# A change to a kernel

A Trainium2 kernel in raw Bass. Each change is traced through the code before it is run; then its result is given, and at the end why.

## The inputs

The reference program's inputs, by name, type and shape:

~~~text
L0_attn_states: float32 [4, 1024, 256]
L0_attn_Wq: float32 [256, 1024]
L0_attn_bq: float32 [1024]
L0_attn_Wk: float32 [256, 1024]
L0_attn_bk: float32 [1024]
L0_attn_Wv: float32 [256, 1024]
L0_attn_bv: float32 [1024]
L0_attn_Wo: float32 [1024, 256]
L0_attn_bo: float32 [256]
L0_ffn_wqkv: float32 [2, 256, 1536]
L0_ffn_q_scale: float32 [2, 64]
L0_ffn_k_scale: float32 [2, 64]
L0_ffn_wo: float32 [2, 512, 256]
L0_ffn_ln_g: float32 [2, 256]
L0_ffn_ln_b: float32 [2, 256]
L0_ffn_w1: float32 [2, 256, 1364]
L0_ffn_b1: float32 [2, 1364]
L0_ffn_w2: float32 [2, 682, 256]
L0_ffn_b2: float32 [2, 256]
L0_c: float32 [4, 256]
L0_wmod: float32 [256, 1536]
~~~

## The kernel

This version passes the check below. Parts that the changes do not touch are left out, as marked.

~~~python
import numpy as np
import concourse.bass as bass
from concourse import mybir
from contextlib import ExitStack
F32 = mybir.dt.float32
F32R = mybir.dt.float32r
F16 = mybir.dt.float16
ALU = mybir.AluOpType
ACT = mybir.ActivationFunctionType
AX = mybir.AxisListType
ds = bass.ds
P = 128
B, S, D = 4, 1024, 256
KT = D // P
NT = B * S // P
TB = S // P
H, DH = 16, 64
HP = H // 2
CH = 512
NC = S // CH
# ... lines 21 to 24 left out
VW = 2 * DH + 2
MASKED = -1.0e30
CREDIT = 4
def at(n):
    return n + CREDIT
def hold(eng, tick, *waits):
    for sem, value in waits:
        eng.wait_ge(sem, value)
    eng.sem_inc(tick, 1)
def f32(ap):
    return ap.bitcast(F32)
class Allocator:
    def __init__(self, nc, ctx):
        self.nc, self.ctx = nc, ctx
    def sb(self, name, shape, dt=F32):
        return self.ctx.enter_context(self.nc.sbuf_tensor(name, shape, dt))
    def ps(self, name, shape, dt=F32):
        return self.ctx.enter_context(self.nc.psum_tensor(name, shape, dt))
    def sems(self, prefix, names):
        return [self.ctx.enter_context(self.nc.semaphore(prefix + n)) for n in names.split()]
def three_products(pe, out, w_hi, w_lo, x_hi, x_lo, first, last):
    pe.matmul(out, w_hi, x_hi, start=first, stop=False, skip_group_check=True)
    pe.matmul(out, w_hi, x_lo, start=False, stop=False, skip_group_check=True)
    return pe.matmul(out, w_lo, x_hi, start=False, stop=last, skip_group_check=True)
def variance_steps(dve, chain, n, st, mean2, tmp, var, var_ready):
    dve.tensor_tensor(tmp[:, 0, :], st[:, :, 1], st[:, :, 4], ALU.subtract).then_inc(chain, 1)
# ... lines 51 to 58 left out
def phase_modulation_and_norm1(nc, io, scr, keep):
    with ExitStack() as ctx:
# ... lines 61 to 73 left out
        hi = a.sb("n1_hi", [P, NC, KT, CH], F32R)
        lo = a.sb("n1_lo", [P, NC, KT, CH], F32R)
# ... lines 76 to 83 left out
        out_hi = a.sems("n1_", "out_hi0 out_hi1")
        out_lo = a.sems("n1_", "out_lo0 out_lo1")
        with nc.Block() as block:
            @block.sync
            def _(sp):
# ... lines 89 to 96 left out
                with sp.Fori(0, B) as b:
                    for c in range(NC):
                        cols = slice(c * CH, (c + 1) * CH)
                        sp.wait_ge(hi_done, at(b * NC + c + 1))
                        sp.dma_start(scr["hT_hi"][b, :, :, cols], f32(hi[:, c])).then_inc(out_hi[c], 16)
                        sp.wait_ge(lo_done, at(b * NC + c + 1))
                        sp.dma_start(scr["hT_lo"][b, :, :, cols], f32(lo[:, c])).then_inc(out_lo[c], 16)
# ... lines 104 to 127 left out
            def _(dve):
# ... lines 129 to 188 left out
                with dve.Fori(0, B) as b:
                    for c in range(NC):
                        dve.wait_ge(hi_done, at(b * NC + c + 1))
                        dve.wait_ge(out_lo[c], 16 * b + 16)
                        dve.tensor_tensor(lo[:, c], full[:, c], f32(hi[:, c]), ALU.subtract).then_inc(lo_done, 1)
# ... lines 194 to 225 left out
V_, Q_, K_ = range(3)
# ... lines 227 to 232 left out
def phase_attention(nc, io, scr, keep):
    with ExitStack() as ctx:
# ... lines 235 to 243 left out
        w_hi = a.sb("at_w_hi", [P, 3, KT, P], F32R)
        w_lo = a.sb("at_w_lo", [P, 3, KT, P], F32R)
        stage = a.sb("at_stage", [P, 2, CH])
        qk = [[[a.sb(f"at_{n}{i}{part}", [P, S], F16) for part in ("hi", "lo")] for n in "qk"] for i in range(2)]
        vT = [a.sb(f"at_vT_{part}", [P, S], F16) for part in ("hi", "lo")]
# ... lines 249 to 260 left out
        ps_s = [a.ps(f"at_ps_s{i}", [P, 2, CH]) for i in range(2)]
# ... lines 262 to 274 left out
        with nc.Block() as block:
            @block.sync
            def _(sp):
                def load_hT(b):
                    for part, name in enumerate(("hT_hi", "hT_lo")):
                        sp.dma_start(f32(hT[:, b % 2, part]), scr[name][b % B]).then_inc(ld_hT, 16)
# ... lines 281 to 305 left out
            def _(pool):
                pool.sem_inc(pj_lo, CREDIT)
                pool.memset(shift[:], SCORE_SHIFT).then_inc(const_done, 1)
                for i in range(2):
                    pool.memset(v[i][:, :, :, DH:DH + 2], 1.0).then_inc(const_done, 1)
                def split_projection(base, i, dst):
                    w, c = PROJ[i]
                    cols = slice(c * CH, (c + 1) * CH)
                    hi, lo = vT if w == V_ else qk[dst][w - 1]
                    hold(pool, tick, (pj_hi, at(base + i + 1)))
                    pool.tensor_tensor(lo[:, cols], stage[:, i % 2, :], hi[:, cols], ALU.subtract).then_inc(pj_lo, 1)
# ... lines 317 to 324 left out
            def _(dve):
                for s in (p_hi_done, p_lo_done, wl_done, r_done, cx_done, vt_lo, ct_lo, yg_done, x1_done):
                    dve.sem_inc(s, CREDIT)
                def split_weights(n):
                    dve.wait_ge(wh_done, at(n + 1))
                    dve.tensor_tensor(w_lo[:], w_raw[:], f32(w_hi[:]), ALU.subtract).then_inc(wl_done, 1)
                def low_values(n, dst):
                    dve.wait_ge(vt_mm, 2 * n + 2)
                    dve.tensor_copy(v[dst][:, :, :, DH + 2:VW], ps_m16[0]).then_inc(vt_lo, 1)
                def normalise(n, count):
                    dve.wait_ge(pv_done, at(count))
                    dve.reciprocal(rsum[:], o_view()[:, :, :, DH]).then_inc(r_done, 1)
                    dve.wait_ge(r_done, at(n + 1))
                    dve.tensor_tensor(ctx_tok[:].rearrange("p t h d -> p h t d"), o_view()[:, :, :, 0:DH],
                                      rsum[:].unsqueeze(3).broadcast_to([P, 2, CT, DH]), ALU.mult).then_inc(cx_done, 1)
                def low_context(n, hp, c):
                    dve.wait_ge(ct_hi, at(n + 1))
                    cols = slice(c * CH, (c + 1) * CH)
                    dve.tensor_tensor(cT_lo[:, hp, cols], ps_m[c][:], f32(cT_hi[:, hp, cols]), ALU.subtract).then_inc(ct_lo, 1)
# ... lines 344 to 349 left out
                dve.tensor_tensor(wo_lo[:], xio[:], f32(wo_hi[:]), ALU.subtract).then_inc(wo_done, 1)
                with dve.Fori(0, B) as b:
                    with dve.Fori(0, HP // 2) as j:
                        for par in range(2):
                            hp = j * 2 + par
                            it = b * HP + hp
                            for u, (qc, kt) in enumerate(UNITS):
# ... lines 357 to 363 left out
                                dve.tensor_tensor(p_lo[u % 2][:, :, off:], probs[u % 2][:, :, off:],
                                                  p_hi[u % 2][:, :, off:], ALU.subtract).then_inc(p_lo_done, 1)
# ... lines 366 to 372 left out
                    for c in range(NC):
# ... lines 374 to 381 left out
                        dve.tensor_tensor(xio[:, tiles, :], xio[:, tiles, :],
                                          (ps_s[1], ps_o)[c][:].rearrange("p h (t d) -> p (h t) d", d=D), ALU.add).then_inc(x1_done, 1)
            @block.scalar
            def _(act):
                for s in (exp_done, pj_full, pj_hi, vt_hi, ct_hi, y_done, wh_done):
                    act.sem_inc(s, CREDIT)
                def split_weights(n):
                    hold(act, tick, (ld_w, 48 * n + 48), (pj_mm, at(NPJ * n)))
                    act.activation(w_hi[:], w_raw[:], ACT.Copy).then_inc(wh_done, 1)
                def project(base, i, hp, dst):
# ... lines 392 to 394 left out
                    hi = vT[0] if w == V_ else qk[dst][w - 1][0]
                    act.activation(hi[:, c * CH:(c + 1) * CH], ps_m[i % 2][:], ACT.Tanh,
                                   bias=bias[:, w, ds(hp, 1)]).then_inc(pj_hi, 1)
                def high_values(n, dst):
                    act.wait_ge(vt_mm, 2 * n + 1)
                    act.activation(v[dst][:, :, :, 0:DH], ps_m16[1], ACT.Copy).then_inc(vt_hi, 1)
                def high_context(n, hp, c):
                    hold(act, tick, (ct_mm, n + 1))
                    act.activation(cT_hi[:, hp, c * CH:(c + 1) * CH], ps_m[c][:], ACT.Copy).then_inc(ct_hi, 1)
# ... lines 404 to 411 left out
                act.activation(wo_hi[:], xio[:], ACT.Copy).then_inc(wo_done, 1)
                with act.Fori(0, B) as b:
# ... lines 414 to 431 left out
                    for c in range(NC):
                        for m in range(KT):
# ... lines 434 to 436 left out
                            act.activation(y[:, m, :], (ps_s[1], ps_o)[c][:, m, :], ACT.Tanh, bias=bo[:, m:m + 1]).then_inc(y_done, 1)
            @block.tensor
            def _(pe):
# ... lines 440 to 448 left out
                def values(part, base):
                    pe.wait_ge(pj_lo if part else pj_hi, at(base + NC))
# ... lines 451 to 454 left out
                def scores(par, u):
# ... lines 456 to 467 left out
                    if diagonal:
                        for h in range(2):
                            step = pe.matmul(ps_s[u % 2][:, h, off:off + P], ident16[:], causal[:], start=False, stop=True,
                                             skip_group_check=True)
                    step.then_inc(sc_done, 1)
                def value_products(par, u):
                    qc, kt = UNITS[u]
                    first = max(0, kt - qc * CT)
                    for h in range(2):
                        ones_hi, lo = v[par][:, kt, h, 0:DH + 1], v[par][:, kt, h, DH + 2:VW]
# ... lines 478 to 576 left out
def phase_output(nc, io, scr, keep):
    with ExitStack() as ctx:
# ... lines 579 to 583 left out
        with nc.Block() as block:
# ... lines 585 to 595 left out
            def _(dve):
                for b in range(B):
                    part = h[:, b * TB:(b + 1) * TB, :]
                    gb = modB[:, b, 2 * D:3 * D].unsqueeze(1).broadcast_to([P, TB, D])
                    dve.tensor_tensor(part, part, gb, ALU.mult).then_inc(gated, 1)
                for b in range(B):
                    if b not in POOL_BATCHES:
                        part = h[:, b * TB:(b + 1) * TB, :]
                        dve.wait_ge(gated, b + 1)
                        dve.wait_ge(ld[b], 16)
                        dve.tensor_tensor(part, part, x1[:, b * TB:(b + 1) * TB, :], ALU.add).then_inc(added, 1)
            @block.gpsimd
            def _(pool):
                for b in POOL_BATCHES:
                    part = h[:, b * TB:(b + 1) * TB, :]
                    pool.wait_ge(gated, b + 1)
                    pool.wait_ge(ld[b], 16)
                    pool.tensor_tensor(part, part, x1[:, b * TB:(b + 1) * TB, :], ALU.add).then_inc(added_pool, 1)
L = 2
LH = 8
LP = LH // 2
INNER = LH * DH
# ... lines 618 to 623 left out
def phase_layers(nc, io, scr, keep):
    with ExitStack() as ctx:
        a = Allocator(nc, ctx)
        x, ident, modB = keep["stream"], keep["ident"], keep["modB"]
# ... lines 628 to 634 stand in the diff
        b1 = a.sb("ly_b1", [P, 2 * HT])
        b2 = a.sb("ly_b2", [P, D])
# ... lines 637 to 641 left out
        sq = a.sb("ly_sq", [P, 2, INNER])
# ... lines 643 to 645 left out
        kn = a.sb("ly_kn", [P, INNER])
        xs = a.sb("ly_xs", [P, 2, D])
        ra = a.sb("ly_rope_a", [P, 2, INNER])
        rt = a.sb("ly_rope_t", [P, 2, INNER])
# ... lines 650 to 652 left out
        sums = a.sb("ly_sums", [P, 2, LH])
        rsum = a.sb("ly_rsum", [P, LH])
# ... lines 655 to 671 stand in the diff
        uT, o = cut(o, 2, HT, CH)
        assert o <= 9232
# ... lines 674 to 679 left out
        gl = pr[:].rearrange("p a b c -> p a (b c)")
        uf = rt
# ... lines 682 to 693 stand in the diff
        col0 = flat[:, 10 * NT:15 * NT].rearrange("p (c n) -> p c n", c=5)
        ld_x1 = [a.sems("ly_", f"ld_x1_{b}")[0] for b in range(B)]
        n0_bn, n0_chain, n0_var, n0_std, n0_norm, n0_xn, n0_scaled, n0_first, n0_added = a.sems(
            "ly_n0_", "bn chain var std norm xn scaled first added")
# ... lines 698 to 713 stand in the diff
        def after(eng, name, n):
            eng.wait_ge(s[name], at(n))
        def nth(l, t):
            return l * NT + t
        def nth_rotated(l, t):
            return l * (NT + 1) + t
# ... lines 720 to 725 left out
        def nth_scores(l, t, j):
            return l * (LP * NT + 2) + LP * t + j
        def nth_norm(l, c):
            return l * (NCH + 1) + c
        with nc.Block() as block:
            @block.sync
            def _(sp):
# ... lines 733 to 737 left out
                with sp.Fori(0, L) as l:
                    hold(sp, s["tick"], (s["w_lo_done"], at(4 * l)))
                    hold(sp, s["tick"], (s["rope_q"], at(4 * l)))
                    sp.dma_start(raw[:, qkv_cols].rearrange("p (k n) -> p k n", k=KT),
                                 io["ffn_wqkv"][l].rearrange("(k p) n -> p k n", p=P)).then_inc(s["ld_attn"], 16)
                    sp.dma_start(raw[:, KT * 3 * INNER:A_COLS].rearrange("p (k n) -> p k n", k=LP),
                                 io["ffn_wo"][l].rearrange("(k p) n -> p k n", p=P)).then_inc(s["ld_attn"], 16)
                    sp.dma_start(raw[:, A_COLS:A_COLS + T_COLS], io["rope"]).then_inc(s["ld_attn"], 16)
                    sp.dma_start(rows[:], io["qk_rows"][l].partition_broadcast(P)).then_inc(s["ld_attn"], 16)
# ... lines 747 to 752 stand in the diff
                                 io["w2"][l].rearrange("(k p) n -> p k n", p=P)).then_inc(s["ld_ffn"], 16)
                    sp.dma_start(lncol[:], io["ln_col"][l]).then_inc(s["ld_ffn"], 16)
                    sp.dma_start(b1[:], io["b1_col"][l]).then_inc(s["ld_ffn"], 16)
                    sp.dma_start(b2[:], io["ffn_b2"][l].partition_broadcast(P)).then_inc(s["ld_ffn"], 16)
                    with sp.Fori(0, B) as b:
                        hold(sp, s["tick"], (s["xa_done"], at(l * NT + b * TB + TB)))
# ... lines 759 to 762 left out
            def _(pool):
                start(pool, POOL_SEMS)
# ... lines 765 to 776 stand in the diff
                                       modB[:, b, 0:D].unsqueeze(1).broadcast_to([P, TB, D]), ALU.add).then_inc(n0_added, 1)
                pool.wait_ge(n0_first, 1)
                pool.wait_ge(n0_added, B - 1)
                def carry_over(l, t, par, w):
                    n = nth_transposed(l, t)
                    hold(pool, s["tick"], (s["qkv_mm"], at(3 * nth_projected(l, t) - 3)), (s["ca_out"], at(n)))
                    pool.tensor_copy(hT[:, par, :, 1, 0], f32(carry[:, :, ds(w, 1)]).rearrange("p a b -> p (a b)")).then_inc(s["ca_in"], 1)
                    hold(pool, s["tick"], (s["h_lo"], at(n + 1)))
                    pool.tensor_copy(carry[:, :, ds(w + 1, 1)].rearrange("p a b -> p (a b)"), f32(hT[:, par, :, 1, P])).then_inc(s["ca_out"], 1)
                def stage_tile(par, tile):
                    pool.tensor_copy(xs[:, par, :], x[:, tile, :]).then_inc(s["xs_done"], 1)
                def inverse_norms(l, t, par, extra=0):
                    n = nth_rotated(l, t)
                    hold(pool, s["tick"], (s["fl_done"], at(2 * nth_projected(l, t) + 2)), (s["kn_done"], at(n)),
                         (s["ex_done"], at(LP * (nth(l, t) - 1) + extra)))
                    pool.tensor_tensor(rk[:], norm2[:, 1, 1, :], expo[:], ALU.pow).then_inc(s["pw_done"], 1)
                    pool.tensor_tensor(rq[:, par, :], norm2[:, 0, 1, :], expo[:], ALU.pow).then_inc(s["pw_done"], 1)
                def add_rotated(l, t, i):
                    hold(pool, s["tick"], (s["ra_done"], at(6 * nth_rotated(l, t) + 3 * i + 3)))
                    pool.tensor_tensor(ra[:, i, :], ra[:, i, :], rt[:, i, :], ALU.add).then_inc(s["add_done"], 1)
                def inverse_deviation(l, c):
                    n = nth_norm(l, c)
                    hold(pool, s["tick"], (s["vr"], at(n + 1)), (s["nr"], at(n)))
                    pool.tensor_tensor(nrm[:, 1, :], nrm[:, 0, :], expo[:, 0:CT], ALU.pow).then_inc(s["pw2"], 1)
                with pool.Fori(0, L) as l:
# ... lines 802 to 807 stand in the diff
                    add_rotated(l, 0, 0)
                    add_rotated(l, 0, 1)
# ... lines 810 to 813 left out
                    with pool.Fori(0, B) as b, pool.Fori(0, TB // 2) as jj:
                        for par in range(2):
# ... lines 816 to 818 left out
                            hold(pool, s["tick"], (s["xT_mm"], at(nth_transposed(l, t + 3))))
# ... lines 820 to 823 left out
                    with pool.Fori(0, NCH) as c:
                        hold(pool, s["tick"], (s["xnd"], at(nth_norm(l, c) + 1)))
                        pool.tensor_tensor(x[:, ds(c * CT, CT), :], x[:, ds(c * CT, CT), :],
                                           b2[:].unsqueeze(1).broadcast_to([P, CT, D]), ALU.add).then_inc(s["b2_done"], 1)
                        inverse_deviation(l, c + 1)
            @block.scalar
            def _(act):
                start(act, ACT_SEMS)
                for b in range(B):
                    tiles = slice(b * TB, (b + 1) * TB)
                    act.wait_ge(n0_var, b + 1)
                    act.activation(col0[:, 2, tiles], col0[:, 1, tiles], ACT.Sqrt).then_inc(n0_std, 1)
                    act.wait_ge(n0_norm, 2 * b + 2)
                    for t in range(b * TB, (b + 1) * TB):
# ... lines 838 to 844 stand in the diff
                        part = slice(i * cols // 2, (i + 1) * cols // 2)
                        act.activation(w_hi[:, part], raw[:, part], ACT.Copy).then_inc(s["w_hi_done"], 1)
                def stream_hi(l, t, par):
                    n = nth_transposed(l, t)
                    hold(act, s["tick"], (s["xT_mm"], at(n + 1)), (s["qkv_mm"], at(3 * nth_projected(l, t) - 3)), (s["ca_out"], at(n - 1)))
                    act.activation(hT[:, par, 0, 0, 0:P], ps_misc[:, 0:P], ACT.Copy)
                    act.activation(hT[:, par, 0, 1, 1:P + 1], ps_misc[:, P:2 * P], ACT.Copy).then_inc(s["h_hi"], 1)
                def squares(l, t, i):
# ... lines 853 to 865 stand in the diff
                def exps(l, t, g, j, par):
                    hold(act, s["tick"], (s["nb_done"], at(nth_scores(l, t, j) + 1)))
# ... lines 868 to 871 left out
                    step.then_inc(s["ex_done"], 1)
                def copy_probs(g, j):
                    if j == 2:
# ... lines 875 to 883 stand in the diff
                    for k in range(KT):
                        step = act.activation(ffull[:, k, :], bank[4 + k][:], ACT.Identity,
                                              scale=lncol[:, 0, k:k + 1], bias=lncol[:, 1, k:k + 1])
                    step.then_inc(s["ff_done"], 1)
                def chunk_hi(l, c, par):
# ... lines 889 to 891 left out
                    step.then_inc(s["f_hi"], 1)
                def gelu(n, i):
                    hold(act, s["tick"], (s["gu_mm"], at(2 * (n + i) + 2)), (s["uf_done"], at(n + i - 1)))
                    act.activation(gl[:, i % 2, :], bank[2 + i % 2][:], ACT.Gelu, bias=b1[:, HT + i:HT + i + 1]).then_inc(s["gl_done"], 1)
                def u_high(n, i):
                    hold(act, s["tick"], (s["uf_done"], at(n + i + 1)), (s["y_mm"], at(n)))
                    act.activation(uT[:, 0, i, :], uf[:, i % 2, :], ACT.Copy).then_inc(s["u_hi"], 1)
# ... lines 899 to 911 stand in the diff
                    copy_values(l, 1, 1)
                    stream_hi(l, 2, 0)
                    with act.Fori(0, B) as b, act.Fori(0, TB // 2) as jj:
                        for par in range(2):
# ... lines 916 to 920 left out
                            copy_values(l, t + 2, (jj * 2 + par + 2) % V_RING)
                            exps(l, t, g, 2, par)
# ... lines 923 to 935 stand in the diff
                    split_weights(1, "ld_ffn", 80 * l + 80, F_COLS)
                    act.activation(warm[:], b1[:, 0:1], ACT.Gelu).then_inc(s["warmed"], 1)
                    chunk_full(l, 0)
                    chunk_hi(l, 0, 0)
                    after(act, "warmed", l + 1)
# ... lines 941 to 954 left out
            def _(dve):
                start(dve, DVE_SEMS)
                def scale_batch(b):
                    part = x[:, b * TB:(b + 1) * TB, :]
                    sb, cb = (modB[:, b, i * D:(i + 1) * D].unsqueeze(1).broadcast_to([P, TB, D]) for i in range(2))
                    dve.wait_ge(n0_xn, TB * (b + 1))
                    dve.tensor_tensor(part, part, cb, ALU.mult).then_inc(n0_scaled, 1)
                    if b == 0:
                        dve.wait_ge(n0_scaled, 1)
                        dve.tensor_tensor(part, part, sb, ALU.add).then_inc(n0_first, 1)
                for b in range(B):
                    tiles = slice(b * TB, (b + 1) * TB)
# ... lines 967 to 975 left out
                                             ALU.mult).then_inc(n0_norm, 1)
                    if b:
# ... lines 978 to 984 stand in the diff
                    dve.tensor_tensor(w_lo[:, part], raw[:, part], f32(w_hi[:, part]), ALU.subtract).then_inc(s["w_lo_done"], 1)
                def stream_lo(l, t, par):
                    after(dve, "h_hi", nth_transposed(l, t) + 1)
                    dve.tensor_tensor(hT[:, par, 1, 0, 0:P], ps_misc[:, 0:P], f32(hT[:, par, 0, 0, 0:P]), ALU.subtract)
                    dve.tensor_tensor(hT[:, par, 1, 1, 1:P + 1], ps_misc[:, P:2 * P], f32(hT[:, par, 0, 1, 1:P + 1]),
                                      ALU.subtract).then_inc(s["h_lo"], 1)
                def squared_norms(l, t, i):
                    n = 2 * nth_projected(l, t) + i
                    after(dve, "sq_done", n + 1)
                    after(dve, "pw_done", 2 * nth_projected(l, t))
                    dve.tensor_reduce(norm2[:, i, 0, :], sq[:, i, :].rearrange("p (h d) -> p h d", d=DH), AX.X, ALU.add).then_inc(s["red_done"], 1)
                    after(dve, "red_done", n + 1)
                    dve.tensor_scalar(norm2[:, i, 1, :], norm2[:, i, 0, :], (NORM_FLOOR / (QK_SCALE, 1.0)[i]) ** 2, None,
                                      ALU.max).then_inc(s["fl_done"], 1)
                def rotate(l, t, i, z, w):
                    cos, sin = rope[:, 2 * i, w, :], rope[:, 2 * i + 1, w, :]
                    zh = z.rearrange("p (h d) -> p h d", d=DH)
                    th = rt[:, i, :].rearrange("p (h d) -> p h d", d=DH)
                    half = DH // 2
                    dve.tensor_tensor(ra[:, i, :].rearrange("p (h d) -> p h d", d=DH), zh,
                                      cos.unsqueeze(1).broadcast_to([P, LH, DH]), ALU.mult).then_inc(s["ra_done"], 1)
                    for a0, b0 in ((0, half), (half, 0)):
                        dve.tensor_tensor(th[:, :, a0:a0 + half], zh[:, :, b0:b0 + half],
                                          sin[:, a0:a0 + half].unsqueeze(1).broadcast_to([P, LH, half]), ALU.mult).then_inc(s["ra_done"], 1)
                def rotate_q(l, t, w):
                    rotate(l, t, 0, ps_qkv[0][:], w)
                def rotate_k(l, t, w):
                    after(dve, "kn_done", nth_rotated(l, t) + 1)
                    rotate(l, t, 1, kn[:], w)
                def normalise_keys(l, t):
# ... lines 1015 to 1027 stand in the diff
                    hold(dve, s["tick"], (s["sc_mm"], at(nth_scores(l, t, j) + 1)))
                    for h in range(2):
                        dve.tensor_tensor_reduce(sm[:, j % 2, h, :], ps_s[h][:, 0:2 * P], mask[:, par].rearrange("p a b -> p (a b)"),
                                                 1.0, -3.0e38, ALU.add, ALU.max, small[:, j % 2, 0, h:h + 1]).then_inc(s["mx_done"], 1)
                    after(dve, "mx_done", 2 * nth_scores(l, t, j) + 2)
                    dve.scalar_tensor_tensor(small[:, j % 2, 1, :], small[:, j % 2, 0, :], -1.0, rq[:, par, 2 * j:2 * j + 2],
                                             ALU.mult, ALU.mult).then_inc(s["nb_done"], 1)
                def normalise_out(g, par):
                    after(dve, "ex_done", LP * g + LP)
                    after(dve, "on_done", g)
                    dve.reciprocal(rsum[:], sums[:, par, :]).then_inc(s["rc_done"], 1)
                    after(dve, "rc_done", g + 1)
                    after(dve, "pv_mm", LP * g + LP)
# ... lines 1041 to 1050 stand in the diff
                        after(dve, "ag", CT * n)
                        for t in range(CT):
                            dve.bn_stats(st[:, t, 0:6], x[:, where * CT + t, 0:P]).then_inc(s["bn"], 1)
# ... lines 1054 to 1057 left out
                        dve.sem_inc(s["tick"], 1)
# ... lines 1059 to 1062 left out
                def chunk_normalise(l, c, where):
                    n = nth_norm(l, c)
                    after(dve, "pw2", n + 1)
# ... lines 1066 to 1068 left out
                    for t in range(CT):
                        for k, src in enumerate((x[:, where * CT + t, 0:P], shifted[:, where * CT + t, :])):
                            step = dve.tensor_scalar(xn[:, t, k * P:(k + 1) * P], src, nrm[:, 1, t:t + 1], nrm[:, 2, t:t + 1],
                                                     ALU.mult, ALU.add)
                    step.then_inc(s["xnd"], 1)
                def chunk_lo(l, c, par):
                    after(dve, "f_hi", nth_norm(l, c) + 1)
                    after(dve, "gu_mm", 2 * HT * (l * NCH + c))
                    dve.tensor_tensor(fT_lo[:], ffull[:], f32(fT_hi[:, par]), ALU.subtract).then_inc(s["f_lo"], 1)
                def hidden_full(n, i):
                    after(dve, "gl_done", n + i + 1)
# ... lines 1080 to 1082 left out
                def hidden_lo(n, i):
                    after(dve, "u_hi", n + i + 1)
# ... lines 1085 to 1093 stand in the diff
                    after(dve, "rope_q", 4 * l + 4)
                    squared_norms(l, 0, 0)
                    squared_norms(l, 0, 1)
# ... lines 1097 to 1104 stand in the diff
                    stream_lo(l, 2, 0)
                    after(dve, "msk", (NT // 2 + 1) * l)
                    dve.tensor_copy(mask[:, 0, 1, :], prev_mask[:, 0, :]).then_inc(s["msk"], 1)
                    after(dve, "msk", (NT // 2 + 1) * l + 1)
                    maxima(l, 0, nth(l, 0), 0, 0)
                    maxima(l, 0, nth(l, 0), 1, 0)
                    dve.sem_inc(s["tick"], 1)
                    with dve.Fori(0, B) as b, dve.Fori(0, TB // 2) as jj:
                        for par in range(2):
# ... lines 1114 to 1120 left out
                            if par == 1:
                                m = (NT // 2 + 1) * l + b * (TB // 2) + jj + 1
                                after(dve, "msk", m)
# ... lines 1124 to 1135 stand in the diff
                            after(dve, "wo_mm", g + 1)
                            dve.tensor_tensor(x[:, t, :], x[:, t, :], ps_misc[:, 0:D], ALU.add).then_inc(s["xa_done"], 1)
                    split_weights(4 * l + 2, F_COLS, 0)
                    hold(dve, s["tick"], (s["shift_in"], 128 * l + 128))
# ... lines 1140 to 1142 left out
                    split_weights(4 * l + 2, F_COLS, 1)
                    chunk_lo(l, 0, 0)
                    dve.sem_inc(s["tick"], 1)
                    with dve.Fori(0, NCH // 2) as cc:
                        for par in range(2):
# ... lines 1148 to 1167 left out
                            after(dve, "b2_done", ci + 1)
                            for i in range(2):
                                step = dve.tensor_tensor(x[:, ds(c * CT + 2 * i, 2), :], x[:, ds(c * CT + 2 * i, 2), :],
                                                         bank[6 + i][:].rearrange("p (t d) -> p t d", d=D), ALU.add)
                            step.then_inc(s["ya_done"], 1)
# ... lines 1173 to 1179 stand in the diff
                    for k in range(KT):
                        step = pe.transpose(ps_misc[:, k * P:(k + 1) * P], xs[:, par, k * P:(k + 1) * P], ident[:])
                    step.then_inc(s["xT_mm"], 1)
                def project(l, t, par, i):
                    n = nth_rotated(l, t)
                    if i == 2:
                        after(pe, "ca_in", nth_transposed(l, t) + 1)
                    if i == 0:
                        after(pe, "ra_done", 6 * n - 3)
                    if i == 1:
                        after(pe, "kn_done", n)
                    cols = slice(i * INNER, (i + 1) * INNER)
                    for k in range(KT):
                        step = three_products(pe, ps_qkv[i][:], hT[:, par, 0, k, 0:P], hT[:, par, 1, k, 0:P],
                                              wqkv[0][:, k, cols], wqkv[1][:, k, cols], k == 0, k == KT - 1)
                    step.then_inc(s["qkv_mm"], 1)
                def qk_T(l, t, i):
                    after(pe, "add_done", 2 * nth_rotated(l, t) + i + 1)
                    for j in range(LP):
                        dst = (ps_misc, ps_qkv[2])[i]
                        step = pe.transpose(dst[:, j * P:(j + 1) * P], ra[:, i, j * P:(j + 1) * P], ident[:])
# ... lines 1201 to 1211 stand in the diff
                    if j == 2:
                        after(pe, "pt_done", LP * g + j)
# ... lines 1214 to 1218 left out
                def values(g, j, v_slots):
                    after(pe, "pt_done", LP * g + j + 1)
                    for h in range(2):
                        cols = slice((2 * j + h) * DH, (2 * j + h + 1) * DH)
                        for slot in range(2):
                            step = pe.matmul(ps_pv[:, cols], pT[:, (2 * slot + h) * P:(2 * slot + h + 1) * P], vv[:, v_slots[slot], cols],
                                             start=(j == 0 and h == 0 and slot == 0), stop=(slot == 1), skip_group_check=True)
                    step.then_inc(s["pv_mm"], 1)
                def out_T(g):
                    after(pe, "on_done", g + 1)
                    for j in range(LP):
# ... lines 1230 to 1239 stand in the diff
                    after(pe, "xnd", n + 1)
                    after(pe, "f_hi", n)
# ... lines 1242 to 1245 left out
                def hidden(n, i, par):
                    after(pe, "uf_done", n + i - 1)
                    for gate in range(2):
                        cols = slice((gate * HT + i) * P, (gate * HT + i + 1) * P)
                        for k in range(KT):
                            step = three_products(pe, bank[2 * gate + i % 2][:], w1[0][:, k, cols], w1[1][:, k, cols],
                                                  fT_hi[:, par, k, :], fT_lo[:, k, :], k == 0, k == KT - 1)
                        step.then_inc(s["gu_mm"], 1)
                def hidden_out(n, i):
                    after(pe, "u_lo", n + i + 1)
                    for t in range(CT):
                        step = three_products(pe, bank[6 + t // 2][:, (t % 2) * D:(t % 2 + 1) * D],
# ... lines 1258 to 1260 left out
                with pe.Fori(0, L) as l:
# ... lines 1262 to 1264 left out
                    after(pe, "h_lo", nth_transposed(l, 0) + 1)
                    for i in (2, 0, 1):
                        project(l, 0, 0, i)
# ... lines 1268 to 1279 stand in the diff
                        for par in range(2):
                            t = b * TB + jj * 2 + par
# ... lines 1282 to 1293 left out
                            after(pe, "xa_done", g)
                            qk_T(l, t + 1, 0)
                            after(pe, "v_done", nth_projected(l, t + 2) + 1)
                            qk_T(l, t + 1, 1)
                            values(g, 2, v_slots)
# ... lines 1299 to 1305 stand in the diff
                            scores(l, t + 1, 1, 1 - par)
                            after(pe, "h_lo", nth_transposed(l, t + 3) + 1)
                            project_out(g)
                    hold(pe, s["tick"], (s["sq_done"], at(2 * (NT + 2) * (l + 1))),
                         (s["nb_done"], at((LP * NT + 2) * (l + 1))), (s["xa_done"], at(NT * (l + 1))))
                    chunk_T(l, 0)
                    hold(pe, s["tick"], (s["w_lo_done"], at(4 * l + 4)))
# ... lines 1313 to 1338 left out
def rope_tables():
    half = np.arange(0, DH, 2, dtype=np.float32)
    inv_freq = np.float32(1.0) / np.float32(10000.0) ** (half / np.float32(DH))
    t = np.arange(S, dtype=np.float32)
    freqs = np.concatenate([t[:, None] * inv_freq[None, :]] * 2, axis=-1)
    base = (half + np.float32(0.4 * DH)) / np.float32(1.4 * DH)
# ... lines 1345 to 1354 left out
    before = np.where(k >= q, 0.0, MASKED).astype(np.float32)
# ... lines 1356 to 1403 left out
~~~

## The check

Each version is built for the chip and then run in the instruction-level simulator with its race detector on. The run must end, and the outputs must be finite and agree with the reference within bounds. A version can fail by a data race, a semaphore race, a deadlock, NaN or inf, wrong values, a read of memory that it has not written, or a refusal by the build. The simulator fills memory that was never written with NaN and refuses most reads of bytes that still belong to an earlier tile.

## Change 1, to the kernel above

~~~diff
--- before.py
+++ after.py
@@ -628,7 +628,9 @@
         raw = a.sb("ly_raw", [P, 6144])
         w_hi = a.sb("ly_w_hi", [P, 4608], F32R)
         w_lo = a.sb("ly_w_lo", [P, 4608], F32R)
-        opnd = a.sb("ly_operands", [P, 9232], F32R)
+        with ExitStack() as shared:
+            opnd = Allocator(nc, shared).sb("ly_operands", [P, 9232], F32R)
+        plain = a.sb("ly_operands_plain", [P, 9232])
         rope = a.sb("ly_rope", [P, 4, TB, DH])
         rows = a.sb("ly_rows", [P, 4, DH])
         lncol = a.sb("ly_ln", [P, 2, KT])
@@ -655,17 +657,18 @@
         vv = a.sb("ly_values", [P, V_RING, INNER])
         pT = a.sb("ly_probs_T", [P, 4 * P])
         on = a.sb("ly_on", [P, INNER])
-        def cut(start, *shape):
+        def cut(start, *shape, of=opnd):
             n = int(np.prod(shape))
             names = "abcd"[:len(shape)]
-            v = opnd[:, start:start + n]
+            v = of[:, start:start + n]
             if len(shape) > 1:
                 v = v.rearrange(f"p ({' '.join(names)}) -> p {' '.join(names)}", **dict(zip(names, shape)))
             return v, start + n
         hT, o = cut(0, 2, 2, KT, P + 1)
-        qT, o = cut(o + o % 2, 2, 2, LP, P)
-        kT, o = cut(o, 2, LP, 2 * P)
-        oT, o = cut(o, 2, LP, P)
+        qT, o = cut(o + o % 2, 2, LP, P, of=plain)
+        kT, o = cut(o, LP, 2 * P, of=plain)
+        oT, o = cut(o, LP, P, of=plain)
+        wo, o = cut(o, LP, D, of=plain)
         assert o <= 9232
         fT_hi, o = cut(0, 2, KT, CH)
         fT_lo, o = cut(o, KT, CH)
@@ -682,12 +685,12 @@
         bank = [a.ps(f"ly_ps{i}", [P, CH]) for i in range(8)]
         ps_qkv, ps_s, ps_pt, ps_misc, ps_pv = bank[0:3], bank[3:5], bank[5], bank[6], bank[7]
         wqkv = [w[:, 0:KT * 3 * INNER].rearrange("p (k n) -> p k n", k=KT) for w in (w_hi, w_lo)]
-        wo = [w[:, KT * 3 * INNER:KT * 3 * INNER + LP * D].rearrange("p (k n) -> p k n", k=LP) for w in (w_hi, w_lo)]
         w1 = [w[:, 0:KT * 2 * HT * P].rearrange("p (k n) -> p k n", k=KT) for w in (w_hi, w_lo)]
         w2 = [w[:, KT * 2 * HT * P:KT * 2 * HT * P + HT * D].rearrange("p (k n) -> p k n", k=HT) for w in (w_hi, w_lo)]
         A_COLS, F_COLS = KT * 3 * INNER + LP * D, KT * 2 * HT * P + HT * D
         T_COLS = 4 * TB * DH
-        qkv_cols = slice(0, KT * 3 * INNER)
+        QKV_COLS = KT * 3 * INNER
+        qkv_cols = slice(0, QKV_COLS)
         flat = sm[:].rearrange("p a b c -> p (a b c)")
         st0 = flat[:, 0:6 * NT].rearrange("p (n c) -> p n c", c=6)
         tmp0 = flat[:, 6 * NT:10 * NT].rearrange("p (c n) -> p c n", c=4)
@@ -698,16 +701,16 @@
         names = ("ld_const ld_attn ld_ffn shift_in const_done zeroed "
                  "w_hi_done w_lo_done rope_q "
                  "xT_mm qkv_mm sc_mm pt_mm pv_mm qkT_mm oT_mm wo_mm "
-                 "h_hi ex_done sq_done pt_done o_hi qkT_hi v_done "
-                 "mx_done nb_done h_lo rc_done on_done red_done fl_done ra_done kn_done o_lo qkT_lo xa_done msk "
-                 "ca_in ca_out pw_done add_done xs_done "
+                 "h_hi ex_done sq_done pt_done oT_done qT_done v_done "
+                 "mx_done nb_done h_lo rc_done on_done red_done fl_done ra_done kn_done wo_copied kT_done xa_done msk "
+                 "kz_done ca_in ca_out pw_done add_done xs_done "
                  "warmed bn ag vr nr xnd fT_mm ff_done f_hi f_lo gu_mm gl_done uf_done u_hi u_lo y_mm ya_done pw2 b2_done tick")
         s = dict(zip(names.split(), a.sems("ly_", names)))
         PE_SEMS = "xT_mm qkv_mm sc_mm pt_mm pv_mm qkT_mm oT_mm wo_mm fT_mm gu_mm y_mm"
-        ACT_SEMS = "h_hi ex_done sq_done pt_done o_hi qkT_hi v_done w_hi_done warmed ff_done f_hi gl_done"
-        DVE_SEMS = ("mx_done nb_done h_lo rc_done on_done red_done fl_done ra_done kn_done o_lo qkT_lo xa_done msk "
+        ACT_SEMS = "h_hi ex_done sq_done pt_done oT_done qT_done v_done w_hi_done warmed ff_done f_hi gl_done"
+        DVE_SEMS = ("mx_done nb_done h_lo rc_done on_done red_done fl_done ra_done kn_done wo_copied kT_done xa_done msk "
                     "w_lo_done rope_q bn ag vr nr xnd f_lo uf_done u_lo ya_done")
-        POOL_SEMS = "xs_done ca_in ca_out pw_done add_done u_hi pw2 b2_done"
+        POOL_SEMS = "xs_done kz_done ca_in ca_out pw_done add_done u_hi pw2 b2_done"
         def start(eng, which):
             for n in which.split():
                 eng.sem_inc(s[n], CREDIT)
@@ -747,6 +750,7 @@
                     hold(sp, s["tick"], (s["ya_done"], at(NCH * l)))
                     hold(sp, s["tick"], (s["w_lo_done"], at(4 * l + 2)))
                     hold(sp, s["tick"], (s["rope_q"], at(4 * l + 4)))
+                    hold(sp, s["tick"], (s["wo_copied"], at(l + 1)))
                     sp.dma_start(raw[:, 0:KT * 2 * HT * P].rearrange("p (k n) -> p k n", k=KT),
                                  io["w1"][l].rearrange("(k p) a n -> p k (a n)", p=P)).then_inc(s["ld_ffn"], 16)
                     sp.dma_start(raw[:, KT * 2 * HT * P:F_COLS].rearrange("p (k n) -> p k n", k=HT),
@@ -765,12 +769,10 @@
                 pool.memset(expo[:], -0.5).then_inc(s["const_done"], 1)
                 for b in range(B):
                     pool.memset(shifted[0:1, b * TB, :], 0.0).then_inc(s["zeroed"], 1)
-                for part in range(2):
-                    pool.memset(f32(kT[:, part, :, P:2 * P]), 0.0).then_inc(s["zeroed"], 1)
                 pool.memset(f32(carry[:]), 0.0).then_inc(s["zeroed"], 1)
                 pool.memset(vv[:, V_RING - 1, :], 0.0).then_inc(s["zeroed"], 1)
                 pool.wait_ge(s["const_done"], 1)
-                pool.wait_ge(s["zeroed"], B + 4)
+                pool.wait_ge(s["zeroed"], B + 2)
                 for b in range(1, B):
                     pool.wait_ge(n0_scaled, b + 1)
                     pool.tensor_tensor(x[:, b * TB:(b + 1) * TB, :], x[:, b * TB:(b + 1) * TB, :],
@@ -802,6 +804,7 @@
                     hold(pool, s["tick"], (s["ya_done"], at(NCH * l)))
                     stage_tile(0, 0)
                     stage_tile(1, 1)
+                    pool.memset(kT[:, :, P:2 * P], 0.0).then_inc(s["kz_done"], 1)
                     carry_over(l, 0, 0, 0)
                     stage_tile(0, 2)
                     inverse_norms(l, 0, 0, LP)
@@ -838,7 +841,7 @@
                         act.activation(x[:, t, :], x[:, t, :], ACT.Identity, scale=col0[:, 3, t:t + 1],
                                        bias=col0[:, 4, t:t + 1]).then_inc(n0_xn, 1)
                 act.wait_ge(s["ld_const"], 32)
-                act.wait_ge(s["zeroed"], B + 4)
+                act.wait_ge(s["zeroed"], B + 2)
                 def split_weights(n, ld, ld_n, cols):
                     hold(act, s["tick"], (s[ld], ld_n))
                     for i in range(2):
@@ -853,13 +856,9 @@
                     n = nth_projected(l, t)
                     hold(act, s["tick"], (s["qkv_mm"], at(3 * n + 2 + i)), (s["red_done"], at(2 * n + i - 1)))
                     act.activation(sq[:, i, :], ps_qkv[i][:], ACT.Square, scale=(1 / QK_SCALE, 1.0)[i]).then_inc(s["sq_done"], 1)
-                def qk_hi(l, t, par, i):
-                    hold(act, s["tick"], (s["qkT_mm"], at(2 * nth_rotated(l, t) + i + 1)))
-                    if i == 0:
-                        act.activation(qT[:, par, 0], ps_misc[:].rearrange("p (j q) -> p j q", j=LP), ACT.Copy).then_inc(s["qkT_hi"], 1)
-                    else:
-                        act.activation(kT[:, 0, :, par * P:(par + 1) * P], ps_qkv[2][:].rearrange("p (j q) -> p j q", j=LP),
-                                       ACT.Copy).then_inc(s["qkT_hi"], 1)
+                def copy_queries(l, t, par):
+                    hold(act, s["tick"], (s["qkT_mm"], at(2 * nth_rotated(l, t) + 1)))
+                    act.activation(qT[:, par], ps_misc[:].rearrange("p (j q) -> p j q", j=LP), ACT.Copy).then_inc(s["qT_done"], 1)
                 def copy_values(l, t, slot):
                     hold(act, s["tick"], (s["qkv_mm"], at(3 * nth_projected(l, t) + 1)))
                     act.activation(vv[:, slot, :], ps_qkv[2][:], ACT.Copy).then_inc(s["v_done"], 1)
@@ -875,9 +874,9 @@
                         after(act, "pv_mm", LP * g + j)
                     after(act, "pt_mm", LP * g + j + 1)
                     act.activation(pT[:], ps_pt[:], ACT.Copy).then_inc(s["pt_done"], 1)
-                def out_hi(g):
+                def copy_out(g):
                     hold(act, s["tick"], (s["oT_mm"], at(g + 1)), (s["wo_mm"], at(g)))
-                    act.activation(oT[:, 0].rearrange("p j q -> p (j q)"), ps_pv[:], ACT.Copy).then_inc(s["o_hi"], 1)
+                    act.activation(oT.rearrange("p j q -> p (j q)"), ps_pv[:], ACT.Copy).then_inc(s["oT_done"], 1)
                 def chunk_full(l, c):
                     n = nth_norm(l, c)
                     hold(act, s["tick"], (s["fT_mm"], at(n + 1)), (s["f_lo"], at(n)))
@@ -899,13 +898,12 @@
                 with act.Fori(0, L) as l:
                     after(act, "y_mm", HT * NCH * l)
                     after(act, "f_lo", nth_norm(l, 0))
-                    split_weights(0, "ld_attn", 64 * l + 64, A_COLS)
+                    split_weights(0, "ld_attn", 64 * l + 64, QKV_COLS)
                     stream_hi(l, 0, 0)
                     squares(l, 0, 0)
                     squares(l, 0, 1)
                     copy_values(l, 0, 0)
-                    qk_hi(l, 0, 0, 0)
-                    qk_hi(l, 0, 0, 1)
+                    copy_queries(l, 0, 0)
                     stream_hi(l, 1, 1)
                     squares(l, 1, 0)
                     squares(l, 1, 1)
@@ -923,13 +921,12 @@
                             copy_probs(g, 1)
                             copy_probs(g, 2)
                             exps(l, t, g, 3, par)
-                            qk_hi(l, t + 1, 1 - par, 0)
+                            copy_queries(l, t + 1, 1 - par)
                             copy_probs(g, 3)
-                            qk_hi(l, t + 1, 1 - par, 1)
                             squares(l, t + 2, 0)
                             squares(l, t + 2, 1)
                             stream_hi(l, t + 3, 1 - par)
-                            out_hi(g)
+                            copy_out(g)
                     after(act, "wo_mm", NT * (l + 1))
                     after(act, "sc_mm", (LP * NT + 2) * (l + 1))
                     after(act, "ca_out", (NT + 3) * (l + 1))
@@ -978,7 +975,7 @@
                         scale_batch(b - 1)
                 scale_batch(B - 1)
                 dve.wait_ge(s["ld_const"], 32)
-                dve.wait_ge(s["zeroed"], B + 4)
+                dve.wait_ge(s["zeroed"], B + 2)
                 def split_weights(n, cols, i):
                     part = slice(i * cols // 2, (i + 1) * cols // 2)
                     after(dve, "w_hi_done", n + i + 1)
@@ -1015,13 +1012,10 @@
                     after(dve, "pw_done", 2 * nth_projected(l, t) + 1)
                     dve.tensor_tensor(kn[:].rearrange("p (h d) -> p h d", d=DH), ps_qkv[1][:].rearrange("p (h d) -> p h d", d=DH),
                                       rk[:].unsqueeze(2).broadcast_to([P, LH, DH]), ALU.mult).then_inc(s["kn_done"], 1)
-                def qk_lo(l, t, par, i):
-                    after(dve, "qkT_hi", 2 * nth_rotated(l, t) + i + 1)
-                    if i == 0:
-                        hi, lo, src = qT[:, par, 0], qT[:, par, 1], ps_misc
-                    else:
-                        hi, lo, src = kT[:, 0, :, par * P:(par + 1) * P], kT[:, 1, :, par * P:(par + 1) * P], ps_qkv[2]
-                    dve.tensor_tensor(lo, src[:].rearrange("p (j q) -> p j q", j=LP), f32(hi), ALU.subtract).then_inc(s["qkT_lo"], 1)
+                def copy_keys(l, t, par):
+                    after(dve, "qkT_mm", 2 * nth_rotated(l, t) + 2)
+                    dve.tensor_copy(kT[:, :, par * P:(par + 1) * P],
+                                    ps_qkv[2][:].rearrange("p (j q) -> p j q", j=LP)).then_inc(s["kT_done"], 1)
                 def maxima(l, t, g, j, par):
                     if j >= 2:
                         after(dve, "ex_done", LP * g + j - 1)
@@ -1041,10 +1035,6 @@
                     after(dve, "oT_mm", g)
                     dve.tensor_tensor(on[:].rearrange("p (h d) -> p h d", d=DH), ps_pv[:].rearrange("p (h d) -> p h d", d=DH),
                                       rsum[:].unsqueeze(2).broadcast_to([P, LH, DH]), ALU.mult).then_inc(s["on_done"], 1)
-                def out_lo(g):
-                    after(dve, "o_hi", g + 1)
-                    dve.tensor_tensor(oT[:, 1].rearrange("p j q -> p (j q)"), ps_pv[:], f32(oT[:, 0]).rearrange("p j q -> p (j q)"),
-                                      ALU.subtract).then_inc(s["o_lo"], 1)
                 def chunk_statistics(l, c, step_no, where):
                     n = nth_norm(l, c)
                     if step_no == 0:
@@ -1085,9 +1075,10 @@
                     dve.tensor_tensor(uT[:, 1, i, :], uf[:, i % 2, :], f32(uT[:, 0, i, :]), ALU.subtract).then_inc(s["u_lo"], 1)
                 with dve.Fori(0, L) as l:
                     after(dve, "f_lo", nth_norm(l, 0))
-                    split_weights(4 * l, A_COLS, 0)
-                    split_weights(4 * l, A_COLS, 1)
+                    split_weights(4 * l, QKV_COLS, 0)
+                    split_weights(4 * l, QKV_COLS, 1)
                     stream_lo(l, 0, 0)
+                    dve.tensor_copy(wo, raw[:, QKV_COLS:A_COLS].rearrange("p (k n) -> p k n", k=LP)).then_inc(s["wo_copied"], 1)
                     for i in range(4):
                         dve.tensor_tensor(rope[:, i], raw[:, A_COLS + i * TB * DH:A_COLS + (i + 1) * TB * DH].rearrange("p (t d) -> p t d", d=DH),
                                           rows[:, i, :].unsqueeze(1).broadcast_to([P, TB, DH]), ALU.mult).then_inc(s["rope_q"], 1)
@@ -1097,8 +1088,7 @@
                     rotate_q(l, 0, 0)
                     normalise_keys(l, 0)
                     rotate_k(l, 0, 0)
-                    qk_lo(l, 0, 0, 0)
-                    qk_lo(l, 0, 0, 1)
+                    copy_keys(l, 0, 0)
                     stream_lo(l, 1, 1)
                     squared_norms(l, 1, 0)
                     squared_norms(l, 1, 1)
@@ -1124,12 +1114,10 @@
                                 dve.tensor_copy(mask[:, 0, 1, :], prev_mask[:, (jj + 1) % (TB // 2), :]).then_inc(s["msk"], 1)
                                 after(dve, "msk", m + 1)
                             maxima(l, t, g, 3, par)
-                            qk_lo(l, t + 1, 1 - par, 0)
-                            qk_lo(l, t + 1, 1 - par, 1)
+                            copy_keys(l, t + 1, 1 - par)
                             normalise_out(g, par)
                             stream_lo(l, t + 3, 1 - par)
                             maxima(l, t + 1, g + 1, 0, 1 - par)
-                            out_lo(g)
                             squared_norms(l, t + 2, 0)
                             maxima(l, t + 1, g + 1, 1, 1 - par)
                             squared_norms(l, t + 2, 1)
@@ -1173,7 +1161,7 @@
             @block.tensor
             def _(pe):
                 start(pe, PE_SEMS)
-                pe.wait_ge(s["zeroed"], B + 4)
+                pe.wait_ge(s["zeroed"], B + 2)
                 def stream_T(l, t, par):
                     after(pe, "xs_done", nth_staged(l, t) + 1)
                     after(pe, "h_lo", nth_transposed(l, t))
@@ -1201,11 +1189,10 @@
                     step.then_inc(s["qkT_mm"], 1)
                 def scores(l, t, j, par):
                     after(pe, "mx_done", 2 * nth_scores(l, t, j))
-                    for n, (qx, kx) in enumerate(((0, 0), (0, 1), (1, 0))):
-                        for h in range(2):
-                            rws = slice(h * DH, (h + 1) * DH)
-                            step = pe.matmul(ps_s[h][:, 0:2 * P], qT[rws, par, qx, j, :], kT[rws, kx, j, :], start=(n == 0),
-                                             stop=(n == 2), skip_group_check=True)
+                    for h in range(2):
+                        rws = slice(h * DH, (h + 1) * DH)
+                        step = pe.matmul(ps_s[h][:, 0:2 * P], qT[rws, par, j, :], kT[rws, j, :], start=True, stop=True,
+                                         skip_group_check=True)
                     step.then_inc(s["sc_mm"], 1)
                 def probs_T(g, j):
                     after(pe, "ex_done", LP * g + j + 1)
@@ -1230,10 +1217,10 @@
                         step = pe.transpose(ps_pv[:, j * P:(j + 1) * P], on[:, j * P:(j + 1) * P], ident[:])
                     step.then_inc(s["oT_mm"], 1)
                 def project_out(g):
-                    after(pe, "o_lo", g + 1)
+                    after(pe, "oT_done", g + 1)
                     for k in range(LP):
-                        step = three_products(pe, ps_misc[:, 0:D], oT[:, 0, k, :], oT[:, 1, k, :], wo[0][:, k, :], wo[1][:, k, :],
-                                              k == 0, k == LP - 1)
+                        step = pe.matmul(ps_misc[:, 0:D], oT[:, k, :], wo[:, k, :], start=(k == 0), stop=(k == LP - 1),
+                                         skip_group_check=True)
                     step.then_inc(s["wo_mm"], 1)
                 def chunk_T(l, c):
                     n = nth_norm(l, c)
@@ -1268,12 +1255,15 @@
                     qk_T(l, 0, 0)
                     after(pe, "v_done", nth_projected(l, 0) + 1)
                     qk_T(l, 0, 1)
-                    after(pe, "qkT_lo", 2 * nth_rotated(l, 0) + 2)
+                    after(pe, "qT_done", nth_rotated(l, 0) + 1)
+                    after(pe, "kT_done", nth_rotated(l, 0) + 1)
+                    after(pe, "wo_copied", l + 1)
                     stream_T(l, 1, 1)
                     after(pe, "h_lo", nth_transposed(l, 1) + 1)
                     for i in (2, 0, 1):
                         project(l, 1, 1, i)
                     stream_T(l, 2, 0)
+                    after(pe, "kz_done", l + 1)
                     scores(l, 0, 0, 0)
                     scores(l, 0, 1, 0)
                     with pe.Fori(0, B) as b, pe.Fori(0, TB // 2) as jj:
@@ -1299,7 +1289,8 @@
                             probs_T(g, 3)
                             project(l, t + 2, par, 1)
                             values(g, 3, v_slots)
-                            after(pe, "qkT_lo", 2 * nth_rotated(l, t + 1) + 2)
+                            after(pe, "qT_done", nth_rotated(l, t + 1) + 1)
+                            after(pe, "kT_done", nth_rotated(l, t + 1) + 1)
                             stream_T(l, t + 3, 1 - par)
                             scores(l, t + 1, 0, 1 - par)
                             out_T(g)
~~~

### Trace

1. The hunks, in order.
- Allocation: `opnd` moves into an inner `ExitStack` that closes at once; new F32 tensor `plain` [P, 9232].
- `cut` gains `of=`; `qT`, `kT`, `oT` lose the hi/lo axis and, with a new `wo`, are cut from `plain`.
- Old `wo` views of `w_hi`/`w_lo` removed; `QKV_COLS` named.
- Semaphores: `o_hi`→`oT_done`, `qkT_hi`→`qT_done`, `o_lo`→`wo_copied`, `qkT_lo`→`kT_done`, new `kz_done` (Pool credit).
- SP: holds on `wo_copied` before the FFN load into `raw`.
- Pool: two `kT` memsets leave the prologue, `zeroed` waits become `B + 2` on four engines; one `kT` memset per layer.
- ACT: `qk_hi`→`copy_queries`, `out_hi`→`copy_out`, split over `QKV_COLS`.
- DVE: `qk_lo`→`copy_keys`, `out_lo` removed, `wo` copy added.
- PE: single fp32 matmuls in `scores` and `project_out`, new waits.

2. Space. 9232 × 4 = 36928 bytes. The inner context frees `opnd` before `plain` is allocated, so the evident intent is that both names cover the same bytes and nothing grows. The allocator's placement is not printed, and the total cannot be formed. From here `plain` and `opnd` are taken as aliases.

3. Offsets. `hT`: 2·2·2·129 = 1032, columns 0..1032 of `opnd`. `qT`: 2·4·128 = 1024, 1032..2056. `kT`: 4·256 = 1024, 2056..3080. `oT`: 512, 3080..3592. `wo`: 4·256 = 1024, 3592..4616, below 9232. No attention view overlaps `hT`. The FFN views in `opnd`: `fT_hi` 0..2048, `fT_lo` 2048..3072, `uT` after the cuts left out. `F_COLS` fits 4608 with HT = 6 (768·6), so `uT` is 2·6·512 = 6144, 3072..9216. So `qT` overlaps `fT_hi`/`fT_lo`, `kT` overlaps `fT_lo` and the head of `uT`, `oT` and `wo` overlap `uT`.

4. Counts of `zeroed`: B memsets of `shifted`, `carry`, `vv` = B + 2 = 6. All four waits agree.

5. First reads under the name `plain`. `scores(l,0,j,0)` reads `qT[:,0]` (written by `copy_queries(l,0,0)`), `kT[..,0:P]` (`copy_keys(l,0,0)`), `kT[..,P:2P]` (the memset). `project_out` reads `oT` (`copy_out`) and `wo` (the copy). Each is rewritten every layer, so none is read while it holds `opnd` data. In the other direction, `hT` lies below 1032 and the FFN views are written before use as before.

6. The `kT` memset, l = 1: does it wait for layer 0's FFN? `hold(pool, ..., (s["ya_done"], at(NCH * l)))` precedes it. `ya_done` follows the last add from `bank[6+i]`, which needs the final `y_mm` (that wait is in left-out lines), and matmuls complete in program order per the Trainium skill, TensorE page. That covers PE reads of `fT_lo` and `uT`. PE waits `kz_done` at(l+1) = 5, then 6, before `scores`. DVE's first write of that half, `copy_keys(l,1,1)`, waits on `qkT_mm` 2·nth_rotated(l,1)+2, incremented by a `qk_T` issued after PE's `kz_done` wait. Ordered.

7. The `wo` copy. Read of `raw[:, 3072:4096]`: DVE has passed `w_hi_done` in `split_weights`, and ACT raised that after `ld_attn` ≥ 64l+64, all four DMAs. Write over `uT` at l = 1: ACT's loop head waits `y_mm` at HT·NCH·l before `w_hi_done`; that covers PE reads, ACT's `u_high` writes and DVE's `hidden_lo`, since `y_mm` follows `u_lo`. PE waits `wo_copied` at(l+1); SP waits the same value before overwriting `raw`. The next attention load waits on `w_lo_done` at(4l), far later. At layer end ACT waits `wo_mm` at NT(l+1) before the FFN writes. This access is closed.

8. `qT_done`/`kT_done` counts. One increment in the prologue plus NT in the loop = 33 per layer = the stride of `nth_rotated`. l = 0: prologue wait at(1); t = 0 waits at(2); t = 31 at(33); l = 1 prologue at(34). `qkT_mm` gives two per tile: queries wait 2n+1, keys 2n+2. The counts match, and no cycle appears: `copy_keys(t+1)` needs `qk_T(t+1,1)`, issued before PE's `kT_done` wait.

9. `copy_keys` and bank 2. ACT's `copy_values(t+2)` reads `ps_qkv[2]`; PE waits `v_done` before `qk_T(l,t+1,1)` writes it; DVE reads after `qkT_mm`. The next PE write of bank 2 follows the `kT_done` wait. `kT` write against earlier `scores`: scores(t, j) must precede `qk_T(t+1,1)` on PE; `maxima(l,t,g,3)` sits before `copy_keys` on DVE and waits `sc_mm` for j = 3. Closed by that wait.

10. `copy_queries` and bank 6. PE waits `xa_done` g before `qk_T(t+1,0)`; `stream_T(t+3)` rewrites the bank after `qT_done`. `qT[:,1-par]` was last read by scores of tile t−1, older than the `qkT_mm` increment waited on. The removed `qk_hi(..,1)` took with it ACT's wait on `qkT_mm` 2n+2; the following `squares` carries its own `qkv_mm` wait and reads banks 0 and 1 only.

11. Removal of `out_lo`: bank 7 (`ps_pv`). `copy_out(g)` reads it after `oT_mm`; `project_out(g)` waits `oT_done` g+1; the next writer, `values(g+1,0)`, is issued after that wait. DVE's `normalise_out(g+1)` waits `pv_mm`. `normalise_out(g)` precedes `out_T(g)` through `on_done`. `oT` rewrite waits `wo_mm` at(g). The removed wait on `o_hi` guarded only the removed instruction; `xa` has its own `wo_mm` wait.

12. Layer end, tile t+1 = 32. Do the last `copy_queries`/`copy_keys` land before the FFN writes? PE waits both in the last trip, then issues `scores`; ACT waits `sc_mm` (LP·NT+2)(l+1) = 130 before the FFN. `fT_lo` writes follow `f_hi`. Closed by `sc_mm`.

13. Row tiles in `scores`: h = 0 uses partitions 0–63 into bank 3, h = 1 partitions 64–127 into bank 4. The Trainium skill, PSUM page, forbids different row tiles in one bank; these banks differ. `start=True` clears only that bank's bits, and nothing accumulates there. `project_out` opens its group with `start=(k == 0)`.

14. Operand types and precision. Both operands of each new matmul are F32 in SBUF, written as F32 by ACT, DVE and Pool; `values` already multiplies F32 `pT` by F32 `vv`. Full fp32 products replace a three-term split, so accuracy does not fall. Shapes: `wo` [P,4,256] against `raw` 1024 columns with k = 4; `oT` 512 against `ps_pv` 512. `QKV_COLS` = 3072, halves 1536, two increments per call as before.

15. Weighing. No traced access is unordered and no count disagrees. The remaining risk is the aliasing of step 2, either space or ownership of bytes under two names; step 5 found a write under each name before its first read. The riskiest new access is the `kT` memset over `fT_lo`, closed by the `ya_done` hold and `after(pe, "kz_done", l + 1)`. The forecast is a pass.

Verdict before the run: it passes the check (chance of passing: 66 in 100).

### Result

The version passed the check. It also gave the right result on a Trainium2 chip.

## Why change 1 passed

A near version read memory that it had not written, or went out of bounds:

~~~text
RuntimeError: Attempt to read data for sbuf tensor ly_operands_plain (id: 63) accessed memory that's potentially conflicting with
  - ly_operands (line 40, 
~~~

From that version to this one (the hunks that bear on the fault; 6 others are left out):

~~~diff
--- before.py
+++ after.py
@@ -769,9 +770,8 @@
                 for b in range(B):
                     pool.memset(shifted[0:1, b * TB, :], 0.0).then_inc(s["zeroed"], 1)
-                pool.memset(kT[:, :, P:2 * P], 0.0).then_inc(s["zeroed"], 1)
                 pool.memset(f32(carry[:]), 0.0).then_inc(s["zeroed"], 1)
                 pool.memset(vv[:, V_RING - 1, :], 0.0).then_inc(s["zeroed"], 1)
                 pool.wait_ge(s["const_done"], 1)
-                pool.wait_ge(s["zeroed"], B + 3)
+                pool.wait_ge(s["zeroed"], B + 2)
                 for b in range(1, B):
                     pool.wait_ge(n0_scaled, b + 1)
@@ -805,4 +805,5 @@
                     stage_tile(0, 0)
                     stage_tile(1, 1)
+                    pool.memset(kT[:, :, P:2 * P], 0.0).then_inc(s["kz_done"], 1)
                     carry_over(l, 0, 0, 0)
                     stage_tile(0, 2)
@@ -1263,4 +1264,5 @@
                         project(l, 1, 1, i)
                     stream_T(l, 2, 0)
+                    after(pe, "kz_done", l + 1)
                     scores(l, 0, 0, 0)
                     scores(l, 0, 1, 0)
~~~

`plain` takes the bytes that the closed `shared` stack freed from `opnd`. The deciding rule comes from the check and the message, not from a skill page: bytes last written as `ly_operands` may not be read as `ly_operands_plain`.

`kT` spans columns 2056..3080, over `fT_lo` (2048..3072) and the first 8 columns of `uT`, which each layer's FFN rewrites under the other name. At the next layer's start `copy_keys(l, 0, 0)` writes only `kT[:, :, 0:P]`, yet `scores(l, 0, 0, 0)` reads all of `kT[rws, j, :]`.

The line that keeps this right is the per-layer `pool.memset(kT[:, :, P:2 * P], 0.0)`. It stands behind the `ya_done` hold and is awaited by `after(pe, "kz_done", l + 1)`.

The near version cleared that half once, in the prologue. Its message, as far as it is printed, names the two tensors but no instruction. The read is likely the first `scores` of l = 1, taking a half that the FFN of l = 0 wrote last.

The original kernel also cleared `kT` only once. There `kT` began at column 3080, over `uT` and not `fT_lo`, but both views were cut from `opnd`, so the read was allowed. The stale scores were likely removed by `mask`, whose set-up is left out in part. The near version on a chip: not run.

The trace in hindsight. Steps 5 and 6 decided it: every `plain` view is rewritten in each layer before its first read, and the memset sits between `ya_done` and `kz_done`.

Step 3 is false in "`uT` after the cuts left out": no cut is left out, `uT` follows `fT_lo` directly at 3072, the start that step used.

Step 2 assumed the aliasing; the near version's message confirms it, and the pass settles the space doubt. Step 3 inferred HT = 6, which is not printed. Step 6 rested on a left-out `y_mm` wait, steps 9 and 11 on the left-out part of the PE loop. Step 14 argued F32 legality from the passing code; the build and the chip run settle it.

To carry over. When a change lays a second tensor name over the bytes of another and the two take turns inside a loop, check that every region read under one name is written under that name in the same trip. A clear of such a region done once before the loop covers only the first trip.
